# A change to a kernel

A Trainium2 kernel in raw Bass. Each change is traced through the code before it is run; then its result is given, and at the end why.

## The inputs

The reference program's inputs, by name, type and shape:

~~~text
L0_attn_x: float32 [2, 1024, 256]
L0_attn_Wq: float32 [256, 256]
L0_attn_Wk: float32 [256, 256]
L0_attn_Wv: float32 [256, 256]
L0_attn_Wo: float32 [256, 256]
L0_ffn_router_w: float32 [256, 16]
L0_ffn_W1: float32 [16, 256, 512]
L0_ffn_W2: float32 [16, 512, 256]
L1_attn_Wq_down: float32 [256, 48]
L1_attn_q_norm_w: float32 [48]
L1_attn_Wq_up: float32 [48, 2048]
L1_attn_Wq_rope: float32 [256, 1024]
L1_attn_Wkv_down: float32 [256, 64]
L1_attn_kv_norm_w: float32 [64]
L1_attn_Wk_up: float32 [64, 2048]
L1_attn_Wv_up: float32 [64, 2048]
L1_attn_Wk_rope: float32 [256, 1024]
L1_attn_Wout: float32 [2048, 256]
L1_ffn_base_w: float32 [256, 256]
L1_ffn_base_b: float32 [256]
L1_ffn_router_w: float32 [8, 256]
L1_ffn_router_b: float32 [8]
L1_ffn_lora_A: float32 [8, 256, 16]
L1_ffn_lora_B: float32 [8, 16, 256]
~~~

## The kernel

This version passes the check below. Parts that the changes do not touch are left out, as marked.

~~~python
from contextlib import ExitStack
import numpy as np
import concourse.bass as bass
from concourse import mybir
F32 = mybir.dt.float32
F32R = mybir.dt.float32r
I32 = mybir.dt.int32
U32 = mybir.dt.uint32
ALU = mybir.AluOpType
ACT = mybir.ActivationFunctionType
AX_X = mybir.AxisListType.X
AX_XY = mybir.AxisListType.XY
P = 128
BATCH, SEQ, D = 2, 1024, 256
NT = BATCH * SEQ // P
TB = SEQ // P
KD = D // P
# ... lines 18 to 24 left out
HG = 4
NG0 = H0 // HG
VW = 32
H1, RD, HD1, DQL, DKVL = 16, 64, 128, 48, 64
NP1 = H1 // 2
# ... lines 30 to 33 left out
LE, LR = 8, 16
# ... lines 35 to 37 left out
C_ID, C_ONE, C_TRI, C_LOW, C_IOTA, C_TILE = 0, 128, 256, 384, 512, 528
# ... lines 39 to 60 left out
        self.handle, self.base = handle, each * rep + (0 if pool_dma else 1)
    def at(self, n):
        return self.base + n
def bcast(ap, axis, n):
    ap = ap.unsqueeze(axis)
    shape = list(ap.shape)
    shape[axis] = n
    return ap.to_broadcast(shape)
# ... lines 69 to 73 left out
    def sb(self, ctx, name, shape, dt=F32):
        return ctx.enter_context(self.nc.sbuf_tensor(name, shape, dt))
# ... lines 76 to 82 left out
        for handle in self.fresh:
# ... lines 84 to 129 left out
class ExpertSums:
    NG = 4
    PER = NT // NG
    def __init__(self, g, rep):
        S = lambda name, each, **kind: g.sem("moe_" + name, each, rep, **kind)
# ... lines 135 to 158 left out
    def add(self, dve, q, s_mv):
# ... lines 160 to 174 left out
def expert_weights(g, dram, rep):
    S = lambda name, each: g.sem("moe_" + name, each, rep)
    s_rw, s_w1, s_w2 = S("loaded_router", 32), S("loaded_W1", 64), S("loaded_W2", 64)
# ... lines 178 to 185 left out
def moe_stage(nc, g, dram, rep):
    S = lambda name, each, **kind: g.sem("moe_" + name, each, rep, **kind)
    s_w1, s_w2 = S("loaded_W1", 64), S("loaded_W2", 64)
# ... lines 189 to 208 left out
    BT = NT // NB4
    AHEAD = 2
    with ExitStack() as ctx:
        sb = lambda name, shape, dt=F32: g.sb(ctx, f"moe{rep}_{name}", shape, dt)
        RW, W2 = g.RW, g.W2
        XT = sb("XT", [P, BT, KD, P])
# ... lines 215 to 232 left out
        GH = g.GH
# ... lines 234 to 242 left out
        GR = sb("GR", [P, NT])
# ... lines 244 to 250 left out
        bank = g.bank
        rank_view = lambda b: bank(4 + b % 2)[:, 0:BT * NE].rearrange("p (t e) -> p t e", e=NE)
        slot_map = bank(7)[:, 0:NTILE + 2]
        with nc.Block(no_gpsimd_drain=True) as block:
# ... lines 255 to 264 left out
            def _(dve):
# ... lines 266 to 371 left out
                then_wait(dve.tensor_tensor(S2[:, :], S1[:, :], ZD[:, :], ALU.add))
                dve.tensor_scalar(DI[:, :], S2[:, :], -1.0, None, ALU.add).then_inc(s_di.handle, 1)
                dve.wait_ge(s_exp.handle, s_exp.at(1))
                then_wait(dve.tensor_scalar(GS[:, :], GE[:, :], 1.0, None, ALU.add))
                then_wait(dve.reciprocal(GR[:, :], GS[:, :]))
                then_wait(dve.tensor_scalar(GA[:, :], GR[:, :], 0.5, None, ALU.mult))
                then_wait(dve.tensor_tensor(GB[:, :], GA[:, :], GE[:, :], ALU.mult))
                then_wait(dve.tensor_tensor(LO[:, :], IF[:, :, 0], IF[:, :, 1], ALU.is_lt))
                then_wait(dve.tensor_scalar(HI[:, :], LO[:, :], -1.0, 1.0, ALU.mult, ALU.add))
# ... lines 381 to 384 left out
                then_wait(dve.tensor_tensor(GH[:, :, :], PT[:, :, :, 0], PT[:, :, :, 1], ALU.add))
# ... lines 386 to 399 left out
            def _(act):
                norm_sd_act(act, g, s_mv, s_sd)
                for t in range(NT):
# ... lines 403 to 405 left out
                    act.copy(XT[:, t % BT], bank(t % 2)[:, 0:KD * P].rearrange("p (k s) -> p k s", s=P)).then_inc(s_xtc.handle, 1)
                    if t % BT == BT - 1:
                        b = t // BT
                        act.wait_ge(s_lgp.handle, s_lgp.at(t + 1))
                        act.copy(LG[:, t - BT + 1:t + 1, :].rearrange("p t e -> p (t e)"), bank(2 + b % 2)[:, 0:BT * NE]).then_inc(s_lgc.handle, 1)
# ... lines 411 to 416 left out
                with act.Fori(0, NTILE // 2) as i:
# ... lines 418 to 421 left out
                    for u in range(2):
                        act.wait_ge(s_y.handle, s_y.at(2 * i + u + 1))
                        act.wait_ge(s_yf.handle, s_yf.at(i))
                        act.copy(YS[:, u, :], bank(6 + u)[:, 0:D]).then_inc(s_yc.handle, 1)
            @block.tensor
            def _(pe):
                ident = g.C[:, C_ID:C_ID + P]
# ... lines 429 to 479 left out
                pe.wait_ge(s_w2.handle, s_w2.at(64))
# ... lines 481 to 531 left out
def attention_stage(nc, g, dram):
    S = lambda name, **kind: g.sem("att_" + name, **kind)
# ... lines 534 to 537 left out
    s_pj, s_hi, s_lo, s_rows = S("qk_in_psum"), S("high_parts"), S("low_parts"), S("rows_placed")
# ... lines 539 to 541 left out
    s_atp, s_atc, s_wo, s_x = S("outrowsT_in_psum"), S("outrowsT_copied"), S("projected"), S("x_updated")
    NG = BATCH * NG0
    HB = SEQ // 2
# ... lines 545 to 589 left out
    with ExitStack() as ctx:
        sb = lambda name, shape, dt=F32: g.sb(ctx, "att_" + name, shape, dt)
        WQK, WV, WO = sb("Wqk", [P, KD, NG0, P]), sb("Wv", [P, KD, D]), sb("Wo", [P, KD, D])
        XNS, XT = sb("XNS", [P, 2, D]), sb("XT", [P, KD, BATCH * SEQ])
# ... lines 594 to 604 left out
        bank, banks = g.bank, g.banks
        ident = g.C[:, C_ID:C_ID + P]
# ... lines 607 to 609 left out
        heads = lambda ap, d: ap.rearrange("p (h d) -> p h d", d=d)
# ... lines 611 to 621 left out
        with nc.Block() as block:
# ... lines 623 to 644 left out
            def _(pool):
                pool.wait_ge(s_x.handle, s_x.at(0))
                pool.memset(MB[:, :], 0.0).then_inc(s_fill.handle, 1)
                def later_tiles(b):
# ... lines 649 to 651 left out
                    for n, i in enumerate(range(TB - 3, -1, -1)):
# ... lines 653 to 655 left out
                        pool.tensor_tensor(heads(VS[:, i, :], DH0), after, dense(TB * b + i + 1), ALU.add).then_inc(s_suf.handle, 1)
                def cut_later_keys(G, s):
# ... lines 658 to 663 left out
                    pool.affine_select(part, part, [[0, 2], [1, P]], ALU.is_ge, 0.0, base=0, channel_multiplier=-1).then_inc(s_cut.handle, 1)
                def normalized(t):
                    if t >= 2:
                        pool.wait_ge(s_xtp.handle, s_xtp.at(t - 1))
                    pool.tensor_scalar(XNS[:, t % 2, :], g.X[:, t, :], g.MV[:, t, 0:1], g.RS[:, t:t + 1], ALU.subtract, ALU.mult).then_inc(s_xn.handle, 1)
                def later_parts(G, q):
# ... lines 670 to 676 left out
                    pool.tensor_tensor(F1[:, :, :, :], lv_rows(G // NG0, q)[:, :, hs].rearrange("p t (h d) -> p t h d", d=DH0), bcast(e0, 3, DH0), ALU.mult).then_inc(s_f1.handle, 1)
                    pool.tensor_tensor(D1[:, :, :], e0, bcast(g.C[:, C_CNT + 4 * q:C_CNT + 4 * q + 4], 2, HG), ALU.mult).then_inc(s_f1.handle, 1)
                def out_rows(G, q):
# ... lines 680 to 683 left out
                    pool.tensor_tensor(ao_rows(G // NG0, q)[:, :, hs].rearrange("p t (h d) -> p t h d", d=DH0), F2[:, :, :, :], bcast(RC[:, :, :], 3, DH0), ALU.mult).then_inc(s_ao.handle, 1)
# ... lines 685 to 706 left out
            def _(pe):
# ... lines 708 to 822 left out
                pe.wait_ge(s_x.handle, s_x.at(0))
# ... lines 824 to 845 left out
                for G in range(NG):
                    for s in range(NSL):
# ... lines 848 to 863 left out
                        if projected_at(G, s):
                            K, half = projected_at(G, s)
                            misc(s_lo, 2 * K + half + 1)
# ... lines 867 to 869 left out
                for i in range(TB + 1):
# ... lines 871 to 875 left out
                    if i:
                        if i >= 3:
                            pe.wait_ge(s_x.handle, s_x.at(t - 2))
                        out_projection(t - 1, bank((i - 1) % 2))
            @block.scalar
            def _(act):
                act.wait_ge(s_x.handle, s_x.at(0))
                def xt_copy(t, src):
                    act.wait_ge(s_xtp.handle, s_xtp.at(t + 1))
                    act.copy(XT[:, :, t * P:(t + 1) * P], src[:, 0:KD * P].rearrange("p (k s) -> p k s", s=P)).then_inc(s_xtc.handle, 1)
                def values_copy(t, src):
                    act.wait_ge(s_vp.handle, s_vp.at(t + 1))
                    act.copy(dense(t), heads(src[:, 0:D], DH0)).then_inc(s_vc.handle, 1)
                def later_copy(t, src):
                    act.wait_ge(s_lp.handle, s_lp.at(t + 1))
                    act.copy(lv_tile(t), src[:, 0:D]).then_inc(s_lc.handle, 1)
                def high(G, half, src):
# ... lines 893 to 895 left out
                    act.copy(r32(SH[:, half * HB:(half + 1) * HB]), src[:, :]).then_inc(s_hi.handle, 1)
                def max_copies(G, q):
                    n = 2 * G + q
                    act.wait_ge(s_mt.handle, s_mt.at(n + 1))
                    for h in range(2):
                        act.copy(QT[max_row(h), G % 2, h, q * HB:(q + 1) * HB], MISC[VW * h:VW * h + 1, :]).then_inc(s_nm.handle, 1)
# ... lines 902 to 916 left out
                def out_copy(G, q):
# ... lines 918 to 921 left out
                    act.copy(OT[:, :], bank(6)[:, :]).then_inc(s_oc.handle, 1)
                def outrows_copy(t, src):
# ... lines 924 to 926 left out
                    act.copy(AT[:, t % 2], src[:, 0:KD * P].rearrange("p (k s) -> p k s", s=P)).then_inc(s_atc.handle, 1)
# ... lines 928 to 936 left out
                ones = lambda n: bcast(one, 1, n)
# ... lines 938 to 956 left out
                act.activation(beside[:, :, DH0 + 1:VW], bcast(one[:, 0:VW - DH0 - 1], 1, NT * H0), ACT.Copy, scale=0.0).then_inc(s_afill.handle, 1)
                act.activation(beside[:, :, DH0:DH0 + 1], bcast(one[:, 0:1], 1, NT * H0), ACT.Copy, scale=1.0).then_inc(s_afill.handle, 1)
# ... lines 959 to 983 left out
            def _(dve):
                dve.wait_ge(s_x.handle, s_x.at(0))
                dve.tensor_copy(SEEN[:, 0:3 * P].rearrange("p (n k) -> p n k", k=P), bcast(one, 1, 3)).then_inc(s_c.handle, 1)
                dve.tensor_copy(SEEN[:, 3 * P:HB], g.C[:, C_LOW:C_LOW + P]).then_inc(s_c.handle, 1)
                dve.tensor_tensor(SLOW[:, :], g.C[:, C_LOW:C_LOW + P], ident, ALU.subtract).then_inc(s_c.handle, 1)
                def summed(n):
                    for q in range(2 * n, 2 * n + 2):
                        expert.add(dve, q, s_mv)
# ... lines 992 to 998 left out
                def low(G, half, src):
                    dve.wait_ge(s_hi.handle, s_hi.at(2 * G + half + 1))
                    part = slice(half * HB, (half + 1) * HB)
                    dve.tensor_tensor(r32(SL[:, part]), src[:, :], SH[:, part], ALU.subtract).then_inc(s_lo.handle, 1)
# ... lines 1003 to 1036 left out
                def sums(G, q):
# ... lines 1038 to 1043 left out
                    dve.tensor_tensor(F2[:, :, :, :], u[:, :, :, 0:DH0], F1[:, :, :, :], ALU.add).then_inc(s_f2.handle, 1)
                    dve.tensor_tensor(D2[:, :, :], u[:, :, :, DH0], D1[:, :, :], ALU.add).then_inc(s_f2.handle, 1)
                    dve.wait_ge(s_f2.handle, s_f2.at(2 * n + 2))
                    dve.reciprocal(RC[:, :, :], D2[:, :, :]).then_inc(s_rc.handle, 1)
                def updated(t, src):
                    dve.wait_ge(s_wo.handle, s_wo.at(t + 1))
                    xt = g.X[:, t, :]
                    dve.tensor_tensor(xt, src[:, 0:D], xt, ALU.add).then_inc(s_x.handle, 1)
                    dve.wait_ge(s_x.handle, s_x.at(t + 1))
                    dve.bn_stats(g.ST[:, t, :], xt)
# ... lines 1054 to 1085 left out
                        if projected_at(G, s):
                            low(*projected_at(G, s), MISC)
                sums(NG - 1, 1)
                for i in range(TB):
                    updated(TB + i, bank(i % 2))
def lora_stage(nc, g, dram, rep, ahead=None, out=None):
    S = lambda name, each: g.sem("lora_" + name, each, rep)
    s_w = S("weights", 64)
    s_mv, s_sd, s_rs = norm_sems(g, 3 + 2 * rep)
    s_xn, s_xtp, s_xtc = S("xn_tile", NT), S("xnT_in_psum", NT), S("xnT_copied", NT)
    s_pr, s_mid, s_hb, s_bias = S("mids_in_psum", NT), S("mids_copied", NT), S("half_bias", 1), S("bias_added", NT)
    s_step, s_max, s_idx, s_e = S("routing_step", LORA_STEPS), S("top_probs", NT), S("top_experts", NT), S("exps", 2)
    s_gm, s_mtp, s_mtc, s_lo, s_x = S("gated", NT), S("midsT_in_psum", NT), S("midsT_copied", NT), S("outputs", NT), S("x_updated", NT)
# ... lines 1099 to 1105 stand in the diff
        WB, WL, BL, BI = sb("Wbase", [P, KD, D]), sb("Wlora", [P, KD, NL]), sb("B", [P, D]), sb("biases", [P, D + LE])
        XN, XT, HB = sb("XN", [P, NR, D]), sb("XT", [P, NT, KD, P]), sb("HB", [P, D])
        ML, LG = sb("ML", [P, NT, NL]), sb("LG", [P, NT, LE])
# ... lines 1109 to 1117 stand in the diff
            def _(sp):
                g.credit(sp)
                if sums:
                    sums.load(sp, range(2))
                sp.dma_start(WL[:, :, :], dram["Wlora"]).then_inc(s_w.handle, 16)
                sp.dma_start(WB[:, :, :], dram["Wbase"]).then_inc(s_w.handle, 16)
                sp.dma_start(BL[:, :], dram["Blora"]).then_inc(s_w.handle, 16)
                sp.dma_start(BI[:, :], dram["biases"].to_broadcast([P, D + LE])).then_inc(s_w.handle, 16)
                if ahead:
                    sums.load(sp, range(2, 4))
                    for dst, name in ((ahead.WKT, "WkT"), (ahead.WQT, "WqT"), (ahead.WVT, "WvT"), (ahead.WOU, "Wout")):
                        sp.dma_start(dst[:, :, :], dram[name]).then_inc(ahead.s_w2.handle, 16)
                    sp.dma_start(ahead.WD[:, :, :], dram["Wdown"]).then_inc(ahead.s_w.handle, 16)
# ... lines 1131 to 1134 left out
                    sp.wait_ge(ahead.s_w2.handle, ahead.s_w2.at(64))
                    sp.wait_ge(ahead.s_wp.handle, ahead.s_wp.at(16))
                sp.wait_ge(s_w.handle, s_w.at(64))
                if out is not None:
                    s_out = g.sem("x_stored")
                    rows = out.rearrange("b (t p) d -> p (b t) d", p=P)
                    for n in range(NB4):
                        tiles = slice(n * NT // NB4, (n + 1) * NT // NB4)
                        sp.wait_ge(s_x.handle, s_x.at((n + 1) * NT // NB4))
                        sp.dma_start(rows[:, tiles, :], g.X[:, tiles, :]).then_inc(s_out.handle, 16)
                    sp.wait_ge(s_out.handle, s_out.at(16 * NB4))
            @block.gpsimd
            def _(pool):
                if ahead:
                    pool.wait_ge(s_w.handle, s_w.at(0))
                    pool.memset(ahead.GK[:, :], 0.0).then_inc(ahead.s_gk.handle, 1)
                pool.wait_ge(s_hb.handle, s_hb.at(1))
                for t in range(NT):
                    pool.wait_ge(s_xn.handle, s_xn.at(t + 1))
                    pool.tensor_tensor(g.X[:, t, :], g.X[:, t, :], HB[:, :], ALU.add).then_inc(s_bias.handle, 1)
                if ahead:
                    pool.wait_ge(ahead.s_abc.handle, ahead.s_abc.at(7))
                    pool.tensor_tensor(ahead.WDL[:, :, :], ahead.WD[:, :, :], ahead.WDH[:, :, :].bitcast(F32), ALU.subtract).then_inc(ahead.s_wdl.handle, 1)
                    pool.wait_ge(ahead.s_wh.handle, ahead.s_wh.at(2))
                    pool.tensor_tensor(ahead.WL[:, :], ahead.WP[:, :], ahead.WH[:, :].bitcast(F32), ALU.subtract).then_inc(ahead.s_wl.handle, 1)
                    pool.tensor_tensor(ahead.GL[:, :], ahead.GK[:, 0:P], ahead.GH[:, :].bitcast(F32), ALU.subtract).then_inc(ahead.s_wl.handle, 1)
            @block.tensor
            def _(pe):
                def mids_of(t):
                    if t == 0:
                        pe.wait_ge(s_w.handle, s_w.at(64))
                    pe.wait_ge(s_xtc.handle, s_xtc.at(t + 1))
                    if t >= 2:
                        pe.wait_ge(s_mid.handle, s_mid.at(t - 1))
# ... lines 1169 to 1227 stand in the diff
                    nc.scalar.preload_act_table(ACT.Sqrt)
                else:
                    norm_sd_act(act, g, s_mv, s_sd)
                    nc.scalar.preload_act_table(ACT.Exp)
                def exps(h):
                    act.wait_ge(s_step.handle, s_step.at(h * LORA_STEPS // 2 + 3))
                    act.activation(EX[:, h * HT:(h + 1) * HT, :], SH[:, h * HT:(h + 1) * HT, :], ACT.Exp).then_inc(s_e.handle, 1)
# ... lines 1235 to 1259 stand in the diff
                    act.copy(ahead.WDH[:, :, :], ahead.WD[:, :, :]).then_inc(ahead.s_abc.handle, 1)
                    act.wait_ge(ahead.s_wp.handle, ahead.s_wp.at(16))
                    act.copy(ahead.WH[:, :], ahead.WP[:, :]).then_inc(ahead.s_wh.handle, 1)
                    act.wait_ge(ahead.s_abc.handle, ahead.s_abc.at(2))
                    act.copy(ahead.GH[:, :], ahead.GK[:, 0:P]).then_inc(ahead.s_wh.handle, 1)
                for t in range(NT):
                    act.wait_ge(s_mtp.handle, s_mtp.at(t + 1))
                    if t >= NR:
                        act.wait_ge(s_lo.handle, s_lo.at(t - NR + 1))
                    act.copy(MT[:, t % NR, :], bank(t % 2)[:, 0:P]).then_inc(s_mtc.handle, 1)
            @block.vector
            def _(dve):
# ... lines 1272 to 1274 left out
                def rows(m):
                    if sums:
                        for q in range(2 * m, 2 * m + 2):
                            sums.add(dve, q, s_mv)
                        part_rs_dve(dve, g, s_sd, s_rs, m)
                    for t in range(NR * m, NR * (m + 1)):
                        if t >= NR:
                            dve.wait_ge(s_xtp.handle, s_xtp.at(t - NR + 1))
                        normalize(dve, g, XN[:, t % NR, :], t).then_inc(s_xn.handle, 1)
                if sums:
                    dve.wait_ge(s_x.handle, s_x.at(0))
# ... lines 1286 to 1295 left out
                def routed(h):
                    ts = slice(h * HT, (h + 1) * HT)
                    dve.wait_ge(s_mid.handle, s_mid.at((h + 1) * HT))
                    then_wait(dve.tensor_tensor(LG[:, ts, :], ML[:, ts, LE * LR:NL], bcast(BI[:, D:D + LE], 1, HT), ALU.add))
                    then_wait(dve.tensor_reduce(MX[:, ts], LG[:, ts, :], AX_X, ALU.max))
                    then_wait(dve.tensor_tensor(SH[:, ts, :], LG[:, ts, :], bcast(MX[:, ts], 2, LE), ALU.subtract))
                    dve.wait_ge(s_e.handle, s_e.at(h + 1))
                    then_wait(dve.tensor_reduce(SM[:, ts], EX[:, ts, :], AX_X, ALU.add))
                    then_wait(dve.reciprocal(RC[:, ts], SM[:, ts]))
                    then_wait(dve.tensor_tensor(PB[:, ts, :], EX[:, ts, :], bcast(RC[:, ts], 2, LE), ALU.mult))
# ... lines 1306 to 1308 left out
                        dve.wait_ge(s_max.handle, s_max.at(t + 1))
                        dve.max_index(I8[:, t, :], M8[:, t, :], PB[:, t, :]).then_inc(s_idx.handle, 1)
                    dve.wait_ge(s_idx.handle, s_idx.at((h + 1) * HT))
                    then_wait(dve.tensor_copy(IF[:, ts, :], I8[:, ts, :]))
                    iota = bcast(g.C[:, C_IOTA:C_IOTA + LE], 1, HT)
                    for k in range(2):
                        then_wait(dve.tensor_tensor(OH[:, k, ts], iota, bcast(IF[:, ts, k], 2, LE), ALU.is_equal))
                    then_wait(dve.tensor_tensor(G1[:, ts, :], OH[:, 0, ts], bcast(M8[:, ts, 0], 2, LE), ALU.mult))
                    then_wait(dve.tensor_tensor(G2[:, ts, :], OH[:, 1, ts], bcast(M8[:, ts, 1], 2, LE), ALU.mult))
                    then_wait(dve.tensor_tensor(SH[:, ts, :], G1[:, ts, :], G2[:, ts, :], ALU.add))
                    then_wait(dve.tensor_tensor(TS[:, ts], M8[:, ts, 0], M8[:, ts, 1], ALU.add))
                    then_wait(dve.reciprocal(TR[:, ts], TS[:, ts]))
# ... lines 1321 to 1334 stand in the diff
                        dve.bn_stats(g.ST[:, t, :], g.X[:, t, :])
# ... lines 1336 to 1351 stand in the diff
        S = lambda name: g.sem("mla_" + name)
        self.s_w, self.s_w2, self.s_gk = S("weights"), S("up_weights"), S("key_map_zeroed")
        self.s_abp, self.s_abc, self.s_wdl = S("absorbed_in_psum"), S("absorbed_copied"), S("down_low")
        self.s_wp, self.s_wh, self.s_wl = S("pair_weights"), S("pair_weights_high"), S("pair_weights_low")
        sb = lambda name, shape, dt=F32: g.sb(ctx, "mla_" + name, shape, dt)
        self.WN = sb("norms", [P, NLAT])
        self.WDH, self.WDL = sb("WdownH", [P, KD, NLAT], F32R), sb("WdownL", [P, KD, NLAT], F32R)
        self.RO = sb("rope", [P, 2, SEQ])
        self.GK, self.UV = sb("GK", [DKVL, (NP1 + 1) * P]), sb("UV", [P, NP1, D])
        self.WP = sb("Wpair", [P, KD * 2 * P])
        self.WH, self.WL = sb("WpairH", [P, KD * 2 * P], F32R), sb("WpairL", [P, KD * 2 * P], F32R)
        self.GH, self.GL = sb("GH", [DKVL, P], F32R), sb("GL", [DKVL, P], F32R)
        self.WQT, self.WKT, self.WVT = (g.sb(up, "mla_" + n, [P, H1, m]) for n, m in (("WqT", DQL), ("WkT", DKVL), ("WvT", DKVL)))
        self.WOU, self.WD = g.sb(up, "mla_Wout", [P, H1, D]), g.sb(up, "mla_Wdown", [P, KD, NLAT])
def mla_stage(nc, g, dram, up):
    S = lambda name: g.sem("mla_" + name)
# ... lines 1368 to 1374 left out
    s_pj, s_ro, s_rt, s_hi, s_lo = S("projected"), S("rotary_products"), S("rotated"), S("high_parts"), S("low_parts")
# ... lines 1376 to 1379 left out
    s_o, s_x = S("outputs"), S("x_updated")
    NL = DQL + DKVL
    NS = 2 * TB
    HB = SEQ // 2
    ROT = slice(1, 1 + RD)
    LAT = slice(1 + RD, 1 + RD + DQL)
    USED = slice(0, 1 + RD + DQL)
    A, B, C = 0, 1, 7
# ... lines 1388 to 1392 left out
    def pieces_of(s, last):
        if s < TB:
            done = NLATE + sum(n for at, n in EARLY.items() if at < s)
            return list(range(done, done + EARLY.get(s, 0)))
        done = sum(n for at, n in LATE.items() if at < s)
        return [] if last else list(range(done, done + LATE.get(s, 0)))
# ... lines 1399 to 1404 left out
    with ExitStack() as ctx:
        sb = lambda name, shape, dt=F32: g.sb(ctx, "mla_" + name, shape, dt)
        WN, WDH, WDL, RO = up.WN, up.WDH, up.WDL, up.RO
        GK, UV, WP, WH, WL, GH, GL = up.GK, up.UV, up.WP, up.WH, up.WL, up.GH, up.GL
        bank, banks = g.bank, g.banks
        ident = g.C[:, C_ID:C_ID + P]
        one = g.C[:, C_ONE:C_ONE + DKVL]
        kv = slice(DQL, NL)
# ... lines 1413 to 1418 left out
        PT, PS = sb("PT", [P, 3, 2 * HB]), sb("PS", [P, 2 * HB])
        OT = sb("OT", [P, HB])
        MXP, MB = sb("MXP", [P, 2, 2, 2, 4]), sb("MB", [P, P + 4])
        LA = sb("LA", [P, NP1, SEQ])
        XNS = SL[:, 0, :].rearrange("p (u d) -> p u d", u=2)
# ... lines 1424 to 1434 left out
        def pairs_of_a_sequence(engine, b, pair):
            pair(b * NP1, 0, 0, True, False)
            with engine.Fori(0, NP1 // 2 - 1) as rr:
                pair(b * NP1 + 2 * rr + 1, 2 * rr + 1, 1, False, False)
                pair(b * NP1 + 2 * rr + 2, 2 * rr + 2, 0, False, False)
            pair(b * NP1 + NP1 - 1, NP1 - 1, 1, False, True, b + 1 if b + 1 < BATCH else None)
        with nc.Block() as block:
            @block.sync
            def _(sp):
# ... lines 1444 to 1450 left out
                for b in range(BATCH):
                    def latent_queries(b, u):
                        for dst, src in ((QH, CTH), (QL, CTL)):
                            sp.dma_start(f32(dst[LAT, u, :, :]), bcast(f32(src[DKVL:DKVL + DQL, :]), 1, 2)).then_inc(s_cq[u].handle, 16)
                    def placed(it, buf, half):
                        tok = slice(half * HB, (half + 1) * HB)
                        for src, q, k, s_src in ((SH, QH, KH, s_hi), (SL, QL, KL, s_lo)):
# ... lines 1458 to 1462 left out
                        for src, k, s_src in ((SH, KH, s_hi), (SL, KL, s_lo)):
                            sp.wait_ge(s_src.handle, s_src.at(6 * it + 3 * half + 3))
                            for h in range(2):
                                sp.dma_start(f32(k[LAT, buf, h, tok]), src[h * 64:h * 64 + DQL, 2, :]).then_inc(s_kl.handle, 16)
# ... lines 1467 to 1469 left out
                    def first_rows(b):
                        sp.wait_ge(s_ctl.handle, s_ctl.at(2 * (b + 1)))
                        if b:
                            sp.wait_ge(s_st.handle, s_st.at(NS * (b * NP1 - 1)))
                        latent_queries(b, 0)
                        for half in range(2):
                            placed(b * NP1, 0, half)
                        next_weights(b * NP1 + 1, 2)
                        if b:
                            sp.wait_ge(s_st.handle, s_st.at(NS * b * NP1))
# ... lines 1480 to 1492 left out
            def _(pool):
                pool.wait_ge(s_x.handle, s_x.at(0))
                pool.memset(MB[:, :], 0.0).then_inc(s_made.handle, 1)
                def weights_low(it, r):
                    pool.wait_ge(s_wh.handle, s_wh.at(2 * (it + 1)))
                    pool.tensor_tensor(WL[:, :], WP[:, :], f32(WH[:, :]), ALU.subtract).then_inc(s_wl.handle, 1)
                    pool.tensor_tensor(GL[:, :], GK[:, bass.ds(r * P, P)], f32(GH[:, :]), ALU.subtract).then_inc(s_wl.handle, 1)
                for b in range(BATCH):
                    weights_low(b * NP1 + 1, 1)
                    def sums(it, q, between=None):
                        blk = 2 * it + q
                        for k in range(1, TB):
                            if between and k == 4:
                                between()
# ... lines 1507 to 1511 left out
                            pool.tensor_tensor(PS[:, :], PT[:, slot(0), :] if k == 1 else PS[:, :], PT[:, slot(k), :], ALU.add).then_inc(s_ps.handle, 1)
# ... lines 1513 to 1517 left out
            def _(pe):
                pe.wait_ge(s_x.handle, s_x.at(0))
                pe.wait_ge(s_wdl.handle, s_wdl.at(1))
                for b in range(BATCH):
                    def xn_transposes(b, j):
# ... lines 1523 to 1526 left out
                        for k in range(KD):
                            ins = pe.transpose(rows_bank(b, j)[:, k * P:(k + 1) * P], XNS[:, j % 2, k * P:(k + 1) * P], ident)
# ... lines 1529 to 1539 left out
                    def latent_transposes(b, half):
                        pe.wait_ge(s_cn.handle, s_cn.at(TB * b + 4 * (half + 1)))
                        for t in range(4):
                            ins = pe.transpose(turn_bank(half)[0:NL, t * P:(t + 1) * P], CN[:, b, 4 * half + t, :], ident)
# ... lines 1544 to 1554 left out
                    def latent_keys(it, half):
                        tok = slice(half * HB, (half + 1) * HB)
                        for n, (w, x) in enumerate(((GH, CTH), (GH, CTL), (GL, CTH))):
                            ins = pe.matmul(bank(half_bank[half][2])[:, :], w[:, :], x[0:DKVL, tok], start=(n == 0), stop=(n == 2))
                        ins.then_inc(s_pj.handle, 1)
                    def project(it, half, what):
                        if half == 0 and what == 0:
                            pe.wait_ge(s_wl.handle, s_wl.at(2 * (it + 1)))
                        if half or what == 2:
                            freed = {(0, 2): 1, (1, 1): 3, (1, 0): 2, (1, 2): 4}[half, what]
                            pe.wait_ge(s_lo.handle, s_lo.at(6 * it + freed))
# ... lines 1566 to 1582 left out
                    def max_rows(it, q):
                        blk = 2 * it + q
                        pe.wait_ge(s_mb.handle, s_mb.at(blk + 1))
                        for t in range(4):
                            ins = pe.transpose(bank(A)[:, t * P:(t + 1) * P], MB[:, t:t + P], ident)
# ... lines 1588 to 1599 left out
                    def values_of(step, blk, k):
# ... lines 1601 to 1603 left out
                        for h in range(2):
                            ins = pe.matmul(bank(6)[h * DKVL:(h + 1) * DKVL, :], CN[:, b, k, 0:DKVL], PT[:, slot(k), h * HB:(h + 1) * HB],
                                            start=(k == 0), stop=(k == TB - 1))
                        ins.then_inc(s_v.handle, 1)
                    def denominators(blk):
                        pe.wait_ge(s_ps.handle, s_ps.at((TB - 1) * (blk + 1)))
                        for h in range(2):
                            ins = pe.matmul(bank(A)[h * DKVL:(h + 1) * DKVL, :], one, PS[:, h * HB:(h + 1) * HB], start=True, stop=True)
                        ins.then_inc(s_dn.handle, 1)
                    def first_projections(b, parts):
                        if parts[0] == (0, 0):
                            pe.wait_ge(s_ctl.handle, s_ctl.at(2 * (b + 1)))
                        for half, what in parts:
                            project(b * NP1, half, what)
                    def up_projection(b, i, pieces=()):
                        if i >= 2:
                            pe.wait_ge(s_x.handle, s_x.at(TB * b + i - 1))
                        for k in range(NP1):
                            ins = pe.matmul(bank(4 + i % 2)[:, 0:D], LA[:, k, i * P:(i + 1) * P], UV[:, k, :], start=(k == 0), stop=(k == NP1 - 1))
# ... lines 1623 to 1626 left out
                    def pair(it, r, buf, first, last, after=None):
                        for s in range(NS):
                            todo = pieces_of(s, last)
                            near = (it, buf) if s < TB else (it + 1, 1 - buf)
                            if s == 1 and first:
                                pe.wait_ge(s_x.handle, s_x.at(TB * b))
# ... lines 1633 to 1706 left out
                pe.wait_ge(s_x.handle, s_x.at(TB * BATCH))
            @block.scalar
            def _(act):
                act.wait_ge(s_x.handle, s_x.at(0))
                norm_sd_act(act, g, s_mv, s_sd)
                for b in range(BATCH):
                    def high_rows(b, j):
                        act.wait_ge(s_xtp.handle, s_xtp.at(TB * b + j + 1))
                        act.copy(XTH[:, :, j * P:(j + 1) * P], rows_bank(b, j)[:, 0:KD * P].rearrange("p (k s) -> p k s", s=P)).then_inc(s_xth.handle, 1)
                    def latents(b, j):
# ... lines 1717 to 1722 left out
                        act.copy(CR[:, j, :], down_bank(b, j)).then_inc(s_cc.handle, 1)
# ... lines 1724 to 1727 left out
                    def latent_highs(b, half):
                        act.wait_ge(s_ctp.handle, s_ctp.at(2 * b + half + 1))
                        act.copy(CTH[:, half * HB:(half + 1) * HB], turn_bank(half)[0:NL, :]).then_inc(s_cth.handle, 1)
                    def highs(it, half, whats):
                        for what in whats:
# ... lines 1733 to 1740 left out
                            act.copy(r32(SH[:, what, :]), bank(half_bank[half][what])[:, :]).then_inc(s_hi.handle, 1)
                    def weights_high(it, r):
                        act.wait_ge(s_pj.handle, s_pj.at(6 * it))
                        act.wait_ge(s_wp.handle, s_wp.at(16 * (it + 1)))
                        act.copy(WH[:, :], WP[:, :]).then_inc(s_wh.handle, 1)
                        act.copy(GH[:, :], GK[:, bass.ds(r * P, P)]).then_inc(s_wh.handle, 1)
# ... lines 1747 to 1750 left out
                    def exp_of(it, s, free):
# ... lines 1752 to 1761 left out
                        act.activation(PT[:, slot(k), :], banks(st_bank(s, 0), 2)[:, :], ACT.Exp, scale=MLA_SCALE).then_inc(s_p.handle, 1)
                    def out_copy(blk):
                        act.wait_ge(s_v.handle, s_v.at(TB * (blk + 1)))
                        act.wait_ge(s_la.handle, s_la.at(blk))
                        act.copy(OT[:, :], bank(6)[:, :]).then_inc(s_oc.handle, 1)
# ... lines 1767 to 1837 left out
            def _(dve):
                dve.wait_ge(s_x.handle, s_x.at(0))
                norm_stats_dve(dve, g, s_mv)
                norm_rs_dve(dve, g, s_sd, s_rs)
                for b in range(BATCH):
# ... lines 1843 to 1856 left out
                    def latent_rows(b):
# ... lines 1858 to 1861 left out
                        for j in range(TB):
                            dve.scalar_tensor_tensor(CN[:, b, j, DKVL:NL], CR[:, j, 0:DQL], RS2[:, 0, j:j + 1], WN[:, 0:DQL], ALU.mult, ALU.mult)
                            dve.scalar_tensor_tensor(CN[:, b, j, 0:DKVL], CR[:, j, DQL:NL], RS2[:, 1, j:j + 1], WN[:, DQL:NL], ALU.mult, ALU.mult).then_inc(s_cn.handle, 1)
# ... lines 1865 to 1876 left out
                    def rotated(it, half):
# ... lines 1878 to 1880 left out
                        dve.tensor_tensor(od[:, :], od[:, :], SL[:, 0, :], ALU.add).then_inc(s_rt.handle, 1)
                    def lows(it, half, whats):
                        for what in whats:
# ... lines 1884 to 1886 left out
                            dve.tensor_tensor(r32(SL[:, what, :]), bank(half_bank[half][what])[:, :], SH[:, what, :], ALU.subtract).then_inc(s_lo.handle, 1)
# ... lines 1888 to 1990 left out
                    def updated(b, i):
                        dve.wait_ge(s_o.handle, s_o.at(TB * b + i + 1))
                        xt = g.X[:, b * TB + i, :]
                        dve.tensor_tensor(xt, bank(4 + i % 2)[:, 0:D], xt, ALU.add).then_inc(s_x.handle, 1)
                        dve.wait_ge(s_x.handle, s_x.at(TB * b + i + 1))
# ... lines 1996 to 2024 left out
        g.X = g.sb(ctx, "X", [P, NT, D])
# ... lines 2026 to 2033 left out
        PS = ctx.enter_context(nc.psum_tensor("PS", [P, 8, 512], F32))
        g.bank = lambda n: PS[:, n, :]
        g.banks = lambda n, m: PS[:, n:n + m, :].rearrange("p b c -> p (b c)")
# ... lines 2037 to 2076 left out
def lay_out(a):
# ... lines 2078 to 2085 left out
    heads = lambda w: w.reshape(D, NG0, HG // 2, 2, DH0).transpose(0, 1, 3, 4, 2).reshape(D, NG0, HG * DH0)
# ... lines 2087 to 2116 left out
~~~

## The check

Each version is built for the chip and then run in the instruction-level simulator with its race detector on. The run must end, and the outputs must be finite and agree with the reference within bounds. A version can fail by a data race, a semaphore race, a deadlock, NaN or inf, wrong values, a read of memory that it has not written, or a refusal by the build. The simulator fills memory that was never written with NaN and refuses most reads of bytes that still belong to an earlier tile. The race detector takes semaphore waits and drains, with what follows from them, as order. Queue order serves between TensorE's matmuls and transposes, except in the row-tile case below; on another engine it does not order a compute instruction's write after an earlier compute instruction's read, whatever the distance. It also counts as data races, when nothing orders them, two engines on one PSUM bank and 32-partition quadrant, reads included; two matmuls from different row tiles of one tiling mode into one bank and quadrant; and two Pool instructions in which different Q7 cores both read or both write the same 16 partitions, the cores being counted from each operand's start partition. A wait on an engine's compute instruction covers its earlier compute instructions. Most reads of SBUF or PSUM bytes last written under another tensor's name are refused, padding included.

## Change 1, to the kernel above

~~~diff
--- before.py
+++ after.py
@@ -1099,7 +1099,8 @@
     NL = LE * LR + LE
     NR = 4
     BASE = (4, 5, 6, 7, 2, 3)
-    NB = len(BASE)
+    NB = 2 * len(BASE)
+    GR = 2 * NR
     HT = NT // 2
     with ExitStack() as ctx:
         sb = lambda name, shape, dt=F32: g.sb(ctx, f"lora{rep}_{name}", shape, dt)
@@ -1109,9 +1110,10 @@
         MX, SH, EX, SM, RC, PB = sb("MX", [P, NT]), sb("SH", [P, NT, LE]), sb("EX", [P, NT, LE]), sb("SM", [P, NT]), sb("RC", [P, NT]), sb("PB", [P, NT, LE])
         M8, I8, IF = sb("M8", [P, NT, 8]), sb("I8", [P, NT, 8], U32), sb("IF", [P, NT, 8])
         OH, G1, G2, TS, TR, GT = sb("OH", [P, 2, NT, LE]), sb("G1", [P, NT, LE]), sb("G2", [P, NT, LE]), sb("TS", [P, NT]), sb("TR", [P, NT]), sb("GT", [P, NT, LE])
-        GM, MT = sb("GM", [P, NR, LE * LR]), sb("MT", [P, NR, P])
+        GM, MT = sb("GM", [P, GR, LE * LR]), sb("MT", [P, NR, P])
         sums = g.sums.buffers(ctx) if ahead else None
         bank = g.bank
+        base_out = lambda t: bank(BASE[t // 2 % len(BASE)])[:, t % 2 * D:(t % 2 + 1) * D]
         ident = g.C[:, C_ID:C_ID + P]
         with nc.Block() as block:
             @block.sync
@@ -1169,59 +1171,62 @@
                     for k in range(KD):
                         ins = pe.matmul(bank(2 + t % 2)[:, 0:NL], XT[:, t, k, :], WL[:, k, :], start=(k == 0), stop=(k == KD - 1))
                     ins.then_inc(s_pr.handle, 1)
+                def base(t):
+                    if t >= NB:
+                        pe.wait_ge(s_x.handle, s_x.at(t - t % 2 - NB + 2))
+                    for k in range(KD):
+                        pe.matmul(base_out(t), XT[:, t, k, :], WB[:, k, :], start=(k == 0 and t % 2 == 0), stop=False)
+                def mids_t(t):
+                    pe.wait_ge(s_gm.handle, s_gm.at(t + 1))
+                    if t >= 2:
+                        pe.wait_ge(s_mtc.handle, s_mtc.at(t - 1))
+                    pe.transpose(bank(t % 2)[:, 0:P], GM[:, t % GR, :], ident).then_inc(s_mtp.handle, 1)
+                def queries_into_keys():
+                    pe.wait_ge(ahead.s_w2.handle, ahead.s_w2.at(64))
+                    for h in range(H1):
+                        ins = pe.matmul(bank(6 + h // 8)[0:DKVL, h % 8 * DKVL:h % 8 * DKVL + DQL], ahead.WKT[:, h, :], ahead.WQT[:, h, :], start=True, stop=True)
+                    ins.then_inc(ahead.s_abp.handle, 1)
+                def values_into_output(half):
+                    pe.wait_ge(ahead.s_abc.handle, ahead.s_abc.at(4 if half else 2))
+                    for h in range(8 * half, 8 * half + 8):
+                        ins = pe.matmul(bank(6 + h // 4 % 2)[h % 2 * DKVL:(h % 2 + 1) * DKVL, h // 2 % 2 * D:(h // 2 % 2 + 1) * D],
+                                        ahead.WVT[:, h, :], ahead.WOU[:, h, :], start=True, stop=True)
+                    ins.then_inc(ahead.s_abp.handle, 1)
                 for t in range(NT):
+                    between = t in (NR, 3 * NR) and ahead
+                    if between:
+                        mids_of(t - 1)
+                        if t == NR:
+                            for early in range(NR):
+                                base(early)
+                        else:
+                            queries_into_keys()
+                            values_into_output(0)
+                            values_into_output(1)
                     pe.wait_ge(s_xn.handle, s_xn.at(t + 1))
                     if t >= 2:
                         pe.wait_ge(s_xtc.handle, s_xtc.at(t - 1))
                     for k in range(KD):
                         ins = pe.transpose(bank(t % 2)[:, k * P:(k + 1) * P], XN[:, t % NR, k * P:(k + 1) * P], ident)
                     ins.then_inc(s_xtp.handle, 1)
-                    if t:
+                    if t and not between:
                         mids_of(t - 1)
                 mids_of(NT - 1)
-                def base(t):
-                    if t >= NB:
-                        pe.wait_ge(s_x.handle, s_x.at(t - NB + 1))
-                    for k in range(KD):
-                        pe.matmul(bank(BASE[t % NB])[:, 0:D], XT[:, t, k, :], WB[:, k, :], start=(k == 0), stop=False)
-                def mids_t(t):
-                    pe.wait_ge(s_gm.handle, s_gm.at(t + 1))
-                    if t >= 2:
-                        pe.wait_ge(s_mtc.handle, s_mtc.at(t - 1))
-                    pe.transpose(bank(t % 2)[:, 0:P], GM[:, t % NR, :], ident).then_inc(s_mtp.handle, 1)
-                for t in range(NR):
+                if ahead:
+                    pe.wait_ge(ahead.s_abc.handle, ahead.s_abc.at(6))
+                for t in range(NR if ahead else 0, 2 * NR):
                     base(t)
-                def queries_into_keys():
-                    pe.wait_ge(ahead.s_w2.handle, ahead.s_w2.at(64))
-                    for h in range(H1):
-                        ins = pe.matmul(bank(h // 8)[0:DKVL, h % 8 * DKVL:h % 8 * DKVL + DQL], ahead.WKT[:, h, :], ahead.WQT[:, h, :], start=True, stop=True)
-                    ins.then_inc(ahead.s_abp.handle, 1)
-                def values_into_output(half):
-                    pe.wait_ge(s_mid.handle, s_mid.at(NT))
-                    if half:
-                        pe.wait_ge(ahead.s_abc.handle, ahead.s_abc.at(4))
-                    for h in range(8 * half, 8 * half + 8):
-                        ins = pe.matmul(bank(2 + h // 4 % 2)[h % 2 * DKVL:(h % 2 + 1) * DKVL, h // 2 % 2 * D:(h // 2 % 2 + 1) * D],
-                                        ahead.WVT[:, h, :], ahead.WOU[:, h, :], start=True, stop=True)
-                    ins.then_inc(ahead.s_abp.handle, 1)
+                pe.wait_ge(s_mid.handle, s_mid.at(NT))
                 pe.wait_ge(s_xtc.handle, s_xtc.at(NT))
-                if ahead:
-                    queries_into_keys()
-                    values_into_output(0)
-                    values_into_output(1)
-                    pe.wait_ge(ahead.s_abc.handle, ahead.s_abc.at(6))
-                else:
-                    pe.wait_ge(s_mid.handle, s_mid.at(NT))
-                for t in range(NR, NB):
-                    base(t)
+                late = {1: (8, 9), 3: (10, 11), 7: (12, 13), 9: (14, 15)}
                 mids_t(0)
                 for t in range(NT):
                     if t + 1 < NT:
                         mids_t(t + 1)
                     pe.wait_ge(s_mtc.handle, s_mtc.at(t + 1))
-                    pe.matmul(bank(BASE[t % NB])[:, 0:D], MT[:, t % NR, :], BL[:, :], start=False, stop=True).then_inc(s_lo.handle, 1)
-                    if t and t + NB - 1 < NT:
-                        base(t + NB - 1)
+                    pe.matmul(base_out(t), MT[:, t % NR, :], BL[:, :], start=False, stop=(t % 2 == 1)).then_inc(s_lo.handle, 1)
+                    for ahead_t in late.get(t, ()):
+                        base(ahead_t)
             @block.scalar
             def _(act):
                 if sums:
@@ -1235,25 +1240,30 @@
                 def mids_copy(t):
                     act.wait_ge(s_pr.handle, s_pr.at(t + 1))
                     act.copy(ML[:, t, :], bank(2 + t % 2)[:, 0:NL]).then_inc(s_mid.handle, 1)
+                def absorbed_copies():
+                    act.wait_ge(ahead.s_abp.handle, ahead.s_abp.at(1))
+                    act.wait_ge(ahead.s_gk.handle, ahead.s_gk.at(1))
+                    heads = lambda ap: ap.rearrange("p (h d) -> p h d", d=DKVL)[:, :, 0:DQL]
+                    act.copy(heads(ahead.GK[:, 0:NP1 * P]), heads(g.banks(6, 2)[0:DKVL, :])).then_inc(ahead.s_abc.handle, 1)
+                    act.copy(heads(ahead.GK[:, NP1 * P:(NP1 + 1) * P]), heads(bank(6)[0:DKVL, 0:P])).then_inc(ahead.s_abc.handle, 1)
+                    for m in range(4):
+                        act.wait_ge(ahead.s_abp.handle, ahead.s_abp.at(2 + m // 2))
+                        act.copy(ahead.UV[:, 2 * m:2 * m + 2, :].rearrange("p a d -> p (a d)"), bank(6 + m % 2)[:, :]).then_inc(ahead.s_abc.handle, 1)
                 for t in range(NT):
+                    between = t in (NR, 3 * NR) and ahead
+                    if between:
+                        mids_copy(t - 1)
+                        if t == 3 * NR:
+                            absorbed_copies()
                     if sums and t % NR == 0:
                         part_sd_act(act, g, s_mv, s_sd, t // NR)
                     act.wait_ge(s_xtp.handle, s_xtp.at(t + 1))
                     act.copy(XT[:, t], bank(t % 2)[:, 0:KD * P].rearrange("p (k s) -> p k s", s=P)).then_inc(s_xtc.handle, 1)
-                    if t:
+                    if t and not between:
                         mids_copy(t - 1)
                     if t == HT + 2:
                         exps(0)
                 mids_copy(NT - 1)
-                if ahead:
-                    act.wait_ge(ahead.s_abp.handle, ahead.s_abp.at(1))
-                    act.wait_ge(ahead.s_gk.handle, ahead.s_gk.at(1))
-                    heads = lambda ap: ap.rearrange("p (h d) -> p h d", d=DKVL)[:, :, 0:DQL]
-                    act.copy(heads(ahead.GK[:, 0:NP1 * P]), heads(g.banks(0, 2)[0:DKVL, :])).then_inc(ahead.s_abc.handle, 1)
-                    act.copy(heads(ahead.GK[:, NP1 * P:(NP1 + 1) * P]), heads(bank(0)[0:DKVL, 0:P])).then_inc(ahead.s_abc.handle, 1)
-                    for m in range(4):
-                        act.wait_ge(ahead.s_abp.handle, ahead.s_abp.at(2 + m // 2))
-                        act.copy(ahead.UV[:, 2 * m:2 * m + 2, :].rearrange("p a d -> p (a d)"), bank(2 + m % 2)[:, :]).then_inc(ahead.s_abc.handle, 1)
                 exps(1)
                 if ahead:
                     act.wait_ge(ahead.s_w.handle, ahead.s_w.at(48))
@@ -1321,14 +1331,15 @@
                     then_wait(dve.tensor_scalar(TS[:, ts], TR[:, ts], LORA_SCALE, None, ALU.mult))
                     then_wait(dve.tensor_tensor(GT[:, ts, :], SH[:, ts, :], bcast(TS[:, ts], 2, LE), ALU.mult))
                 def gated(t):
-                    if t >= NR:
-                        dve.wait_ge(s_mtp.handle, s_mtp.at(t - NR + 1))
+                    if t >= GR:
+                        dve.wait_ge(s_mtp.handle, s_mtp.at(t - GR + 1))
                     mid = ML[:, t, 0:LE * LR].rearrange("p (e r) -> p e r", r=LR)
-                    dve.tensor_tensor(GM[:, t % NR, :].rearrange("p (e r) -> p e r", r=LR), mid, bcast(GT[:, t, :], 2, LR), ALU.mult).then_inc(s_gm.handle, 1)
+                    dve.tensor_tensor(GM[:, t % GR, :].rearrange("p (e r) -> p e r", r=LR), mid, bcast(GT[:, t, :], 2, LR), ALU.mult).then_inc(s_gm.handle, 1)
                 def updated(t):
-                    dve.wait_ge(s_lo.handle, s_lo.at(t + 1))
-                    dve.wait_ge(s_bias.handle, s_bias.at(t + 1))
-                    dve.scalar_tensor_tensor(g.X[:, t, :], bank(BASE[t % NB])[:, 0:D], 0.5, g.X[:, t, :], ALU.mult, ALU.add).then_inc(s_x.handle, 1)
+                    dve.wait_ge(s_lo.handle, s_lo.at(t + 2))
+                    dve.wait_ge(s_bias.handle, s_bias.at(t + 2))
+                    xt = g.X[:, t:t + 2, :].rearrange("p t d -> p (t d)")
+                    dve.scalar_tensor_tensor(xt, bank(BASE[t // 2 % len(BASE)]), 0.5, xt, ALU.mult, ALU.add).then_inc(s_x.handle, 2)
                 def partial_stats(t):
                     if rep == 0:
                         dve.wait_ge(s_x.handle, s_x.at(t + 1))
@@ -1336,16 +1347,19 @@
                 routed(0)
                 if sums:
                     rows(3)
-                for t in range(NR):
+                for t in range(GR):
                     gated(t)
                 routed(1)
                 assert n[0] == LORA_STEPS, n[0]
-                for t in range(NT):
+                for t in range(0, NT, 2):
                     updated(t)
-                    if t + NR < NT:
-                        gated(t + NR)
+                    if t + GR < NT:
+                        gated(t + GR)
+                        gated(t + GR + 1)
                     if t:
+                        partial_stats(t - 2)
                         partial_stats(t - 1)
+                partial_stats(NT - 2)
                 partial_stats(NT - 1)
 class LatentWeights:
     def __init__(self, nc, g, ctx, up):
~~~

### Trace

1. Hunks in order.
   - Constants: `NB` goes from 6 to 12 and `GR = 8` is new.
   - `GM` grows from 4 to 8 slots. `base_out(t)` puts two tiles in each bank: tiles 0,1 in bank 4; 2,3 in 5; 4,5 in 6; 6,7 in 7; 8,9 in 2; 10,11 in 3; 12,13 in 4; 14,15 in 5.
   - Tensor: `base`, `mids_t` and the absorbed products move up. With `ahead`, base tiles 0..3 are issued at t=4 and the absorbed products at t=12, now in banks 6 and 7. A `late` table issues tiles 8..15.
   - Scalar: `absorbed_copies` runs at t=12 and reads banks 6 and 7.
   - Vector: `gated` uses 8 slots. `updated` handles two tiles and adds 2 to `s_x`. `partial_stats` runs in pairs.

2. Do two tiles in one bank damage each other's accumulation? The flag is `start=(k == 0 and t % 2 == 0)`. For bank 4, tile 0 k=0 clears the bank's bits and writes columns 0..255, and k=1 adds. Tile 1 k=0 has no start and finds columns 256..511 clear, so it overwrites; its k=1 adds. Both tiles are issued together everywhere: `range(NR)`, `range(NR if ahead else 0, 2 * NR)` and each `late` pair. The low-rank products then add with `start=False`. The Trainium skill states exactly this idiom, start only on the first matmul in a bank and disjoint columns after it. The sums are right.

3. Early `base(0..3)` at t=4: are XT and WB ready? `mids_of(3)` comes first and waits `s_xtc` at 4, so XT[0..3] are copied. `mids_of(0)` waited for `s_w` at 64, so WB is loaded. Banks 4 and 5 have no other user in this block before `updated(0)`.

4. Absorbed products at t=12. `queries_into_keys` waits for `s_w2` at 64, writes banks 6 and 7, and makes `s_abp` 1. The scalar engine makes two GK copies from them (`s_abc` 1, 2). `values_into_output(0)` waits for 2, writes h 0..3 to bank 6 and 4..7 to bank 7, and makes `s_abp` 2. Copies m=0,1 take `s_abc` to 4. Half 1 waits for 4, rewrites both banks, and makes `s_abp` 3. Copies m=2,3 take `s_abc` to 6. `base(4..7)` follows `pe.wait_ge(ahead.s_abc.handle, ahead.s_abc.at(6))`, so PE and ACT never hold one of these banks together.

5. Removed waits: `s_mid` at NT inside `values_into_output` protected banks 2 and 3, and `s_xtc` at NT protected banks 0 and 1 for the query products. The products now avoid those banks. Both waits still stand before `mids_t(0)` and before `late` reaches bank 2 through `base(8)`.

6. Can t=12 deadlock? PE runs `mids_of(11)`, needing `s_xtc` 12 and `s_mid` 10. ACT supplied those at its t=11 and t=10; at t=10 `mids_copy(9)` precedes `exps(0)`. `exps(0)` needs early steps of `routed(0)`, which waits for `s_mid` 8, given at ACT t=8. ACT at t=12 does `mids_copy(11)` (`s_pr` 12, already issued), then `absorbed_copies`, which needs PE, the weights and `s_gk`, the first Pool memset. `rows(3)` needs `part_sd_act` of part 3, which follows `absorbed_copies`; nothing in `absorbed_copies` needs `rows(3)`. On SP the `s_w2` loads follow `sums.load(sp, range(2, 4))`, whose body is left out; nothing printed ties it to a later step.

7. t=4: ACT's `mids_copy(3)` before `part_sd_act(1)` needs `s_pr` 4. PE issues `mids_of(3)` before waiting for `s_xn` 5, needing `s_mid` 2, given at ACT t=2. `t and not between` on both engines avoids a second call, so `s_pr` and `s_mid` still reach 16.

8. Final loop, first trips. `mids_t(0)` needs gated 0. DVE runs gated 0..7 after `routed(0)`, which covers HT = 8 tiles of ML and GT. None of these waits on `s_mtp`, so eight slots are filled freely. PE t=0 and 1 take `s_lo` to 2. `updated(0)` waits for `s_lo` 2 and `s_bias` 2, makes `s_x` 2, then gated 8 and 9 wait for `s_mtp` 1 and 2. Slots 0 and 1 have been transposed by then.

9. Middle trip t=7: `mids_t(8)` needs gated(8), after `updated(0)`. Then `base(12)` waits for `s_x` at 12-0-12+2 = 2, and `base(13)` at 13-1-12+2 = 2. Both mean bank 4 was read. At t=9, `base(14)` and `base(15)` wait for 4, which is `updated(2)` on bank 5, needing `s_lo` 4 and `s_bias` 4. `mids_t(14)` needs gated(14), after `updated(6)`, which needs `s_lo` 8. No cycle appears.

10. Last trip: gated runs at t=0,2,4,6 and reaches tile 15. `updated(14)` waits for `s_lo` 16 and `s_bias` 16; both reach 16. `s_x` totals 8 × 2 = 16, matching its declared `NT`. Are odd waits a problem with steps of 2? `partial_stats(0)` waits for 1 after `updated(2)`, and the value 2 meets it; at-least waits hold. The stored output waits for multiples that 2 reaches.

11. Does `late` cover every tile in time? Tiles 8,9 come at t=1, 10,11 at t=3, 12,13 at t=7 and 14,15 at t=9, each before its low-rank matmul. Without `ahead`, tiles 0..7 come after `mids_of(15)`.

12. Operand shapes: `xt` is 2 × 256 contiguous = 512 columns and the bank view is 512. One PSUM input and one SBUF input on DVE is legal, and one bank is read. `stop` on the odd tile precedes that read. An increment of 2 is unusual: the Trainium skill's rule names 1 for compute semaphores. That is a residual build risk, with no printed refusal.

13. `partial_stats` pairs: 0,1 at t=2, up to 12,13 at t=14, then 14,15 after the loop. All sixteen are done, each after its `s_x` wait.

14. GM grows by 4 × 128 × 4 = 2 KiB per partition, a small growth. GK and UV are written earlier, but GK still follows the Pool memset through `s_gk`, and UV is wholly written before use.

15. Weighing: no fault was found. The riskiest new access is the reuse of banks 6 and 7 by `base(4..7)` after the absorbed products, closed by `s_abc` at 6. The double-tile overwrite of bank 4 is closed by `s_x` at 2. The forecast is a pass.

Verdict before the run: it passes the check (chance of passing: 88 in 100).

### Result

The version passed the check. It also gave the right result on a Trainium2 chip.

## Why change 1 passed

A near version failed with a data race:

~~~text
PsumBankConflict: PSUM bank conflict (core 0): DVE READ(PS) and the earlier PE WRITE(PS) both use PSUM bank 4, partitions 0-31, and nothing orders them: the earlier instruction is PE instruction #2979 and engine DVE is only synchronized with PE instructions through #2977.
Prior Instruction I-8174 :  PE Matmult wait:S[lora_midsT_copied]>=3 out=[dt.float32@PS_set+2304:[[4096, 128], [1, 256]]] in=[dt.float32@lora0_B_set:[[256, 128], [1, 256]], dt.float32@lora0_MT_set+128:[[512, 128], [1, 128]]] start_tensor_calc=False stop_tensor_calc=True tile_size=(128, 128) tile_position=(0, 0)  update:S[lora_outputs]++1
[cut]
~~~

From that version to this one:

~~~diff
--- before.py
+++ after.py
@@ -1337,7 +1337,8 @@
                     dve.tensor_tensor(GM[:, t % GR, :].rearrange("p (e r) -> p e r", r=LR), mid, bcast(GT[:, t, :], 2, LR), ALU.mult).then_inc(s_gm.handle, 1)
                 def updated(t):
-                    dve.wait_ge(s_lo.handle, s_lo.at(t + 1))
-                    dve.wait_ge(s_bias.handle, s_bias.at(t + 1))
-                    dve.scalar_tensor_tensor(g.X[:, t, :], base_out(t), 0.5, g.X[:, t, :], ALU.mult, ALU.add).then_inc(s_x.handle, 1)
+                    dve.wait_ge(s_lo.handle, s_lo.at(t + 2))
+                    dve.wait_ge(s_bias.handle, s_bias.at(t + 2))
+                    xt = g.X[:, t:t + 2, :].rearrange("p t d -> p (t d)")
+                    dve.scalar_tensor_tensor(xt, bank(BASE[t // 2 % len(BASE)]), 0.5, xt, ALU.mult, ALU.add).then_inc(s_x.handle, 2)
                 def partial_stats(t):
                     if rep == 0:
@@ -1351,10 +1352,13 @@
                 routed(1)
                 assert n[0] == LORA_STEPS, n[0]
-                for t in range(NT):
+                for t in range(0, NT, 2):
                     updated(t)
                     if t + GR < NT:
                         gated(t + GR)
+                        gated(t + GR + 1)
                     if t:
+                        partial_stats(t - 2)
                         partial_stats(t - 1)
+                partial_stats(NT - 2)
                 partial_stats(NT - 1)
 class LatentWeights:
~~~

The place most exposed by packing two tiles into one bank is the read in `updated`. Tiles 0 and 1 both live in bank 4, so a read of tile 0's half can meet the low-rank matmul that still writes tile 1's half. Disjoint columns do not help: by the PSUM page, two engines on one bank and quadrant collide whichever bytes they touch, and the check counts it too.

The near version waited `s_lo.at(t + 1)` and read `base_out(t)`. Its message shows exactly this pair of accesses. PE #2979 writes `PS_set+2304`, which is 4 × 512 + 256, the second half of bank 4, from `MT_set+128`, slot 1, and its wait is `lora_midsT_copied` >= 3, which is `s_mtc.at(t + 1)` for t = 1, hence tile 1. DVE was synchronized only through #2977, likely tile 0's low-rank matmul.

The passing lines wait `s_lo.at(t + 2)` and read the whole bank once per pair, with the loop stepping by 2. Both halves are then finished before DVE touches the bank. The next writers are held by `s_x.at(t - t % 2 - NB + 2)`: `base(12)` and `base(13)` both wait for 2, which the paired `s_x` increment supplies only after the bank has been read.

The trace in hindsight. The forecast was right. Step 8 has the deciding fact, "`updated(0)` waits for `s_lo` 2", and step 9 has the matching wait of 2 before `base(12)` and `base(13)`. The trace never asks whether DVE could read one half while PE writes the other, and its last step names banks 6 and 7 as the riskiest instead of the `updated` read. So the closing line was recorded, but its purpose was not.

The result settles step 12's doubt: the increment of 2 built and ran, on a chip as well. It also settles step 6's reliance on the left-out `sums.load` body, since no deadlock occurred.

To carry over. When two accumulators are packed into one PSUM bank and quadrant, check that each TensorE write there, not only into the half being read, either is waited for by the evacuating engine or itself waits for that read.
